# A change to a kernel

A Trainium2 kernel in raw Bass. Each change is traced through the code before it is run; then its result is given, and at the end why.

## The inputs

From the reference program:

~~~python
kernel_name = 'mk_conv_preact_d2_conv_nchw64_r2_44e20b'
~~~

The reference program's inputs, by name, type and shape:

~~~text
x: float32 [2, 32, 48, 48]
L0_conv_W1: float32 [16, 32]
L0_conv_b1: float32 [16]
L0_conv_a1: float32 [1]
L0_conv_W2: float32 [16, 32]
L0_conv_b2: float32 [16]
L0_conv_a2: float32 [1]
L0_conv_Wa: float32 [32, 32]
L0_conv_ba: float32 [32]
L0_conv_aa: float32 [1]
L0_conv_Wd: float32 [32, 32, 3, 3]
L0_conv_bd: float32 [32]
~~~

## The kernel

This version passes the check below. Parts that the changes do not touch are left out, as marked.

~~~python
from contextlib import ExitStack
import concourse.bass as bass
import concourse.mybir as mybir
import numpy as np
F32 = mybir.dt.float32
F32R = mybir.dt.float32r
ALU = mybir.AluOpType
ACT = mybir.ActivationFunctionType
AX = mybir.AxisListType
B, C, H, W = 2, 32, 48, 48
CR = C // 2
Q = H * W
HL, WL = H // 2, W // 2
L = HL * WL
HALF = L // 2
ROWS = 8
CHUNK = ROWS * W
NCH = Q // CHUNK
# ... lines 19 to 23 left out
TPC = 3
JW = W // TPC
NT = B * NCH * TPC
NG = B * NCH
# ... lines 28 to 30 left out
KP = WL + 1
PT = (HL + 2) * KP + 2
KROWS = 5
KB = 5
KEYS = [KROWS * KP] * 4 + [(HL - 4 * KROWS) * KP]
# ... lines 36 to 39 left out
COLS = 30
# ... lines 41 to 54 left out
BLOCKS = NCH + 2
TILE = ROWS * JW
SLOTS = TPC + 2
BLOCK = SLOTS * TILE
NEAR = 3
SHIFTS = [(0, 3), (-1, 3), (1, 2)]
IM2COL = len(SHIFTS) + 3
EMPTIES = {"mean": "dve", "bias_2": "dve", "bias_1": "dve", "bias_a": "dve", "conv2": "dve", "conv1": "dve", "emb": "dve", "ek": "act", "norm": "dve", "inorm": "dve", "zn": "act", "d1": "act",
           "d2": "dve"}
BEFORE = [
    ("xs", 0, (0,)), ("mean", 0, (0,)), ("weights", 0, (0,)), ("bias_2", 0, (0,)), ("conv2", 0, (0, 1)),
# ... lines 66 to 88 stand in the diff
    before = [(name, b, k) for name, b, parts in BEFORE for k in parts]
    starts = [(first + int(k * pace), name, b, k) for name, b, n, first, pace in SPREAD for k in range(n)]
    starts.sort(key=lambda job: job[0])
    gaps = {}
    for eng in ("pe", "act", "dve", "pool"):
        gaps[eng] = {}
# ... lines 95 to 103 stand in the diff
def sums_done(b, name, jb):
    return NSUMS * b + SUMS[name] + SUMS_EVERY[name] * jb + 1
def program(nc, x, params, dct, x1_copy, out):
    before, gaps, behind = side_jobs()
    steps = TPC * NG + BEGIN
    ordered = before + [job for s in range(steps) for n in range(3) for job in gaps["pe"].get((s, n), [])] + behind
# ... lines 110 to 116 left out
    def emptied(n):
        eng = emptier(plan[n])
        return eng, sum(emptier(job) == eng for job in plan[:n + 1])
    with ExitStack() as ctx:
        def sb(name, shape, dt=F32):
# ... lines 122 to 143 left out
        bias = sb("bias", [128, B, 3])
# ... lines 145 to 148 left out
        bd = sb("bd", [128, 2])
        bd6 = sb("bd6", [128, 1])
# ... lines 151 to 159 left out
        vh = sb("vh", [128, Q], F32R)
        vl = sb("vl", [128, Q], F32R)
        vr = sb("vr", [128, Q], F32R)
        v2 = sb("v2", [128, Q])
        wh = [sb(f"wh{b}", [128, L], F32R) for b in range(B)]
        wl = [sb(f"wl{b}", [128, L], F32R) for b in range(B)]
        wr = [sb(f"wr{b}", [128, L], F32R) for b in range(B)]
# ... lines 167 to 172 left out
        with ExitStack() as over:
# ... lines 174 to 180 left out
            mimg = tmp("mimg", [96, BLOCKS * BLOCK], F32R)
# ... lines 182 to 184 left out
            emb = tmp("emb", [128, HL * KP])
# ... lines 186 to 188 left out
        zn = sb("zn", [W, C, H])
        xr = [sb(f"xr{b}", [2 * H, C // 2 * W]) for b in range(B)]
        d1 = sb("d1", [2 * H, C // 2 * W])
# ... lines 192 to 201 left out
        s_vh = sems("match_high_in", NCH)
        s_vl = sems("match_low_in", NCH)
        s_vr = sems("match_ninth_in", NCH)
# ... lines 205 to 213 left out
        s_bd6 = sem("output_bias")
# ... lines 215 to 225 left out
        s_slant = sem("slanted")
        s_sign = sem("slope_signs")
        s_zero = sem("operands_zeroed")
        s_bd = sem("output_bias_in")
        s_apart = sems("odd_taps_zeroed")
# ... lines 231 to 236 left out
        s_xres = sems("x_plus_bias")
# ... lines 238 to 240 left out
        s_dup = sems("match_blocks_doubled")
        s_wimg = sems("ref_image")
# ... lines 243 to 245 left out
        s_sq = sems("squares")
        s_inv = sems("inverse_norms")
        s_wsc = sems("keys_scaled")
        s_whi = sems("keys_high")
        s_w = sems("keys_ready")
# ... lines 251 to 264 left out
        s_x1 = sems("x1_rows")
# ... lines 266 to 272 left out
        def F(ap):
            return ap.bitcast(F32)
# ... lines 275 to 280 left out
        def wait_emptied(eng, name, b, i):
            who, count = emptied(misc_no[name, b, i])
            eng.wait_ge(s_free[who], count)
        def group(eng, name, b, i):
            n = misc_no[name, b, i]
            eng.wait_ge(s_mf, n + 1)
            return bank(n)
        def strided(ap, start, *dims):
            return bass.AP(ap.tensor, ap.offset + start, [list(ap.ap[0])] + [list(d) for d in dims])
        def ninth(eng, n, low, t):
            at = match_rows_at(1 + SHIFTS[2][0], t + 2, 0)
            return eng.dma_start(F(vr[CR * n:CR * (n + 1), CHUNK * t:CHUNK * (t + 1)]),
                                 F(mimg[64 + low:64 + low + CR, at:at + CHUNK]))
        def patches_in(eng, images):
            for g in range(NCH):
                for landed in (s_vh[g], s_vl[g], s_vr[g]):
                    eng.wait_ge(landed, 48 * images)
        def place_free(eng):
            eng.wait_ge(s_mf, misc_no["ek", B - 1, 1] + 1)
            patches_in(eng, B)
            eng.wait_ge(s_wim[B - 1], 16 * IM2COL)
        def perform(jobs, handlers):
            for name, b, i in jobs:
                if name in handlers:
                    handlers[name](b, i)
        def x1(b):
            return v2[x1_rows(b), :]
        def x1_rows(b):
            return slice(2 * C * b, 2 * C * b + C)
# ... lines 310 to 314 left out
        def keys_at(tile, row, n, shift=0):
            at = (row + 1) * KP + 1 + shift
            return nt[:, tile, at:at + n]
        def queries(src, t, jb):
            at = CHUNK * t + TILE * jb
            return src[:, at:at + TILE]
        def match_rows_at(slot, blk, row):
            return BLOCK * blk + TILE * slot + JW * row
# ... lines 323 to 332 left out
        def add_pair(eng, k, which):
            place, dr = place_of(k)
            at = (dr + 1) * KP + 1
            dst = nt[:, COLS + 2 * (k % 2) + which, :]
# ... lines 337 to 341 left out
        def store(eng, b, i, t):
            wait_emptied(eng, "d2", b, i)
            dst = out[b].rearrange("(g p t) k l -> g t k p l", g=2, t=2)
            eng.dma_start(dst[i, t], res[b][H * t:H * (t + 1), CHUNK * i:CHUNK * (i + 1)]
                          .rearrange("k (p l) -> k p l", l=W)).then_inc(s_out, 16)
        def copied_by_act(k, blk):
            return blk % 2 or k >= NG - LAG and blk == KB - 1
        def wait_copied(eng, m):
            k, blk = m // KB, m % KB
            early, late = min(k, NG - LAG), max(k - (NG - LAG), 0)
            if copied_by_act(k, blk):
                eng.wait_ge(s_ya, 2 * early + 3 * late + blk // 2 + 1)
            else:
                eng.wait_ge(s_yd, 3 * early + 2 * late + blk // 2 + 1)
        @block.sync
        def _(sp):
            def load_x(b, quarters):
                src = x[b].rearrange("c h w -> c (h w)")
                for r in quarters:
                    sp.dma_start(x4[b][C * r:C * (r + 1), :],
                                 src[:, QUARTER * r:QUARTER * (r + 1)]).then_inc(s_x4[b], 16)
            def im2col(image, at, row, size, full, last, cols, done):
                pitch = image.shape[1]
                for k, (dx, n) in enumerate(SHIFTS):
                    src = image[32 * k:32 * k + CR, at + dx:at + dx + size]
                    src = bass.AP(src.tensor, src.offset, [[pitch, CR], [row, n], [1, size]])
                    dst = full[3 * CR * k:3 * CR * k + n * CR, cols]
                    sp.dma_start(dst, src).then_inc(done, 16)
                at = at + 2 * row + SHIFTS[2][0]
                src = image[64:64 + CR, at:at + size]
                for n in range(3):
                    sp.dma_start(last[CR * n:CR * (n + 1), cols], src).then_inc(done, 16)
            def ref_patches(b):
                sp.wait_ge(s_const, 6)
                sp.wait_ge(s_wimg[b], 2)
                if b:
                    sp.wait_ge(s_w[b - 1], 2)
                im2col(wimg, 1, WL, L, wim, wim8, slice(0, L), s_wim[b])
            def match_patches(b, t):
                part = 1 if t + 2 < NEAR else 2
                sp.wait_ge(s_before[b], part)
                sp.wait_ge(s_after[b], part)
                if b:
                    sp.wait_ge(s_sc, TPC * (NCH * (b - 1) + t + 1))
                pitch = mimg.shape[1]
                for low, dst, done in ((0, vh, s_vh[t]), (CR, vl, s_vl[t])):
                    for k, (dx, n) in enumerate(SHIFTS):
# ... lines 389 to 395 stand in the diff
                wait_emptied(sp, "emb", b, 1)
                if b:
                    sp.wait_ge(s_mf, misc_no["ek", b - 1, 1] + 1)
                for n in range(4):
                    size = HL // 4 * KP
                    for q in range(4):
                        sp.dma_start(emb[C * n:C * (n + 1), size * q:size * (q + 1)],
                                     emq[C * q:C * (q + 1), size * n:size * (n + 1)]).then_inc(s_emb[b], 16)
            def output_weights():
                sp.wait_ge(s_wdin, 1)
                for u in range(2):
                    for v in range(2):
                        for si in range(u + 1):
                            for sj in range(v + 1):
                                tap = 3 * (0 if si else u + 1) + (0 if sj else v + 1)
                                k, n = C * (2 * u + v), C * (2 * si + sj)
                                sp.dma_start(wdf[k:k + C, n:n + C],
                                             params[0:C, P_WD + C * tap:P_WD + C * (tap + 1)]).then_inc(s_wdin, 16)
            def row_after(b):
                for jb in range(TPC):
                    sp.wait_ge(s_pn, TPC * NCH * b + jb + 1)
                    if b:
                        sp.wait_ge(s_add, sums_done(b - 1, "z5", jb))
                    sp.dma_start(nt[0:128 - JW, DOWN0 + jb, :], nt[JW:128, P0 + jb, :]).then_inc(s_down0[jb], 16)
            def row_before(b):
                for jb in range(TPC):
                    sp.wait_ge(s_pn, TPC * (NCH * (b + 1) - 1) + jb + 1)
                    if b:
                        sp.wait_ge(s_add, sums_done(b - 1, "z0", jb))
                    sp.dma_start(nt[JW:128, UP5 + jb, :], nt[0:128 - JW, P5 + jb, :]).then_inc(s_up5[jb], 16)
            load_x(0, range(2))
            load_x(1, range(4))
            sp.dma_start(b1[:, :], bass.AP(params.tensor, params.offset + P_B1, [[0, 6], [NP, CR], [1, 2]])).then_inc(s_b1, 16)
            output_weights()
            for b in range(B):
                sp.dma_start(bd[x1_rows(b), :], params[64:64 + C, P_BD:P_BD + 2]).then_inc(s_bd, 16)
# ... lines 432 to 444 stand in the diff
            row_before(0)
            row_after(1)
            match_patches(1, 3)
            embedding(1)
            match_patches(1, 4)
            match_patches(1, 5)
# ... lines 451 to 457 stand in the diff
                pairs = x1_copy[b].rearrange("(p t) (h w) -> t h p w", t=2, w=W)
                for t in range(2):
                    dst = xr[b][H * t:H * (t + 1), :].rearrange("h (p w) -> h p w", w=W)
                    sp.dma_start(dst, pairs[t]).then_inc(s_xr[b], 16)
            for i in range(2):
                store(sp, 0, i, 0)
                store(sp, 0, i, 1)
            for i in range(2):
                store(sp, B - 1, i, 0)
            sp.wait_ge(s_out, 16 * 4 * B)
        @block.gpsimd
        def _(pool):
# ... lines 470 to 479 left out
            for blk, row in ((0, 0), (BLOCKS - 1, ROWS - 1)):
                at = match_rows_at(1, blk, row)
                link(pool.memset(F(strided(mimg[:, :], at, (TILE, TPC), (1, JW))), 0.0))
            link(pool.memset(F(strided(mimg[32:64, :], match_rows_at(0, 0, 0), (BLOCK, BLOCKS), (JW, ROWS))), 0.0))
            at = match_rows_at(TPC + 1, 0, 0) + JW - 1
            pool.memset(F(strided(mimg[64:96, :], at, (BLOCK, BLOCKS), (JW, ROWS))), 0.0).then_inc(s_const, 2)
# ... lines 486 to 493 left out
            def pooled(b, _):
                pool.wait_ge(s_x4[b], 16 * 4)
                v = x4[b][:, :].rearrange("p (i u j v) -> p i u j v", u=2, j=WL, v=2)
                if b:
                    pool.wait_ge(s_mf, misc_no["conv2", b - 1, 1] + 1)
# ... lines 499 to 501 left out
                pool.tensor_tensor(x2[:, :].rearrange("p (i j) -> p i j", j=WL), v[:, :, 0, :], v[:, :, 1, :],
                                   ALU.add).then_inc(s_x2[b], 1)
# ... lines 504 to 508 left out
            def mean(b, _):
                inverse_root(gm[b][:, :], mhalf[:, :], s_var[b], s_root[b])
            def squares(b, _):
                pool.wait_ge(s_const, 6)
                pool.wait_ge(s_wimg[b], 2)
                if b:
                    pool.wait_ge(s_mf, misc_no["norm", b - 1, 0] + 1)
                n = L + 2 * WL
                src = wimg[32:64, 0:n]
                pool.tensor_tensor(sq[32:64, 1:1 + n], src, src, ALU.mult).then_inc(s_sqp[b], 1)
# ... lines 519 to 521 left out
                pool.tensor_tensor(sv, sv, sq[0:96, 1 + 2 * WL:1 + 2 * WL + L], ALU.add).then_inc(s_sv[b], 1)
# ... lines 523 to 527 left out
            def inverse_norms(b, _):
                wait_emptied(pool, "norm", b, 0)
                pool.tensor_tensor(nrm[:, 6:12], nrm[:, 0:6], mhalf[0:96, 0:1].to_broadcast([96, 6]),
                                   ALU.pow).then_inc(s_inv[b], 1)
                pool.wait_ge(s_inv[b], 1)
            def pair(k, which):
                if k >= 2:
# ... lines 535 to 543 stand in the diff
                                   nt[:, one, (row1 + 1) * KP + 1:(row1 + 1) * KP + 1 + n],
                                   nt[:, other, (row2 + 1) * KP + 1:(row2 + 1) * KP + 1 + n],
                                   ALU.add).then_inc(s_add, 1)
                pool.wait_ge(s_add, sums_done(b, name, jb))
                if name in TURNED and jb and (b < B - 1 or name != "z5"):
                    pair(NCH * b + TURNED.index(name), jb - 1)
            def wrapped_sums(b, jb):
                for n in (2 * jb, 2 * jb + 1):
                    name, at = ("z5", "z0")[n // TPC], n % TPC
# ... lines 553 to 556 left out
                    else:
                        pool.wait_ge(s_up5[at], 16 * (b + 1))
                        total(b, "z0", at, PAIR0[b] + at, 0, PAIR0[b] + at, 0, UP5 + at, -1, HL)
            def row_sums(g, jb):
# ... lines 561 to 563 left out
                pool.wait_ge(s_pn, TPC * g + jb + 1)
                if t == 1:
                    total(b, "pair0", jb, PAIR0[b] + jb, -1, P0 + jb, -1, P1 + jb, 0, HL + 1)
                elif t == 2:
                    pool.wait_ge(s_down0[jb], 16 * (b + 1))
                    total(b, "z1", jb, P0 + jb, 0, PAIR0[b] + jb, -1, P2 + jb, 1, HL)
                elif t == 3:
                    if b and jb == 0:
                        pool.wait_ge(s_zt, KB * (NCH * (b - 1) + 5))
                        pool.memset(nt[:, P1:P5, 0:KP], 0.0).then_inc(s_edge, 1)
                        pool.wait_ge(s_edge, b)
                    total(b, "pair2", jb, P2 + jb, -1, P2 + jb, -1, P3 + jb, 0, HL + 1)
                    total(b, "z2", jb, P1 + jb, -1, P2 + jb, 0, P1 + jb, -1, HL)
                elif t == 4:
                    total(b, "z3", jb, P2 + jb, -1, P2 + jb, -1, P4 + jb, 1, HL)
                elif t == 5:
                    total(b, "pair4", jb, P4 + jb, -1, P4 + jb, -1, P5 + jb, 0, HL + 1)
                    total(b, "z4", jb, P3 + jb, -1, P4 + jb, 0, P3 + jb, -1, HL)
# ... lines 582 to 588 stand in the diff
            output_weights()
            pool.wait_ge(s_wd, 1)
            for s in range(steps):
                if s < NT:
                    row_sums(s // TPC, s % TPC)
                if s >= TPC * NCH and s // TPC % NCH == 0:
                    wrapped_sums(s // TPC // NCH - 1, s % TPC)
# ... lines 596 to 599 left out
        def _(pe):
# ... lines 601 to 613 left out
            def mean(b, _):
# ... lines 615 to 620 left out
            def bias_2(b, _):
# ... lines 622 to 624 left out
            def bias_1(b, _):
                pe.wait_ge(s_wb1[b], 1)
                o = misc("bias_1", b, 0)
                nc.tensor.matmul(o[0:96, 0:1], wb1[b][0:C, 0, :], gm[b][0:C, 0:1], start=True, stop=True).then_inc(s_mf, 1)
            def bias_a(b, _):
                pe.wait_ge(s_wsf[b], 1)
                o = misc("bias_a", b, 0)
                nc.tensor.matmul(o[:, 0:1], wsf[:, :], gm[b][0:C, 0:1], start=True, stop=True).then_inc(s_mf, 1)
            def conv2(b, i):
# ... lines 634 to 641 left out
            def conv1(b, i):
# ... lines 643 to 647 left out
            def embed(b, i):
# ... lines 649 to 656 left out
            def embed_turned(b, i):
# ... lines 658 to 660 left out
                for k, blk in enumerate(range(4) if i == 0 else range(4, 5)):
                    n, at = KEYS[blk], KROWS * KP * blk
# ... lines 663 to 665 left out
            def norm(b, _):
# ... lines 667 to 673 left out
            def inverse_norms(b, i):
                pe.wait_ge(s_inv[b], 1)
                o = misc("inorm", b, i)
                for n in range(3):
                    last = nc.tensor.matmul(o[:, 96 * n:96 * (n + 1)],
                                            nrm[:, 6 + 3 * i + n:7 + 3 * i + n].to_broadcast([96, 128]), ident[0:96, 0:96],
                                            start=True, stop=True)
                last.then_inc(s_mf, 1)
# ... lines 682 to 695 stand in the diff
                last.then_inc(s_sc, 1)
            def turn(k, blk):
                b = k // NCH
                n, r = KEYS[blk], KROWS * blk
                m = KB * k + blk
                if blk == 0:
                    if k < NG - 2:
                        pe.wait_ge(s_pair, 2 * (k + 1))
                    else:
                        pe.wait_ge(s_other, 2 * (k - NG + 3))
# ... lines 706 to 714 left out
                first, second = COLS + 2 * (k % 2), COLS + 2 * (k % 2) + 1
# ... lines 716 to 721 left out
            def values(k, blk):
                b, n = k // NCH, KEYS[blk]
                wait_copied(pe, KB * k + blk)
                if blk == 0:
                    if k % NCH == 0:
                        wait_emptied(pe, "ek", b, 1)
# ... lines 728 to 733 left out
            def x1_turned(b, i):
                part = x1_rows(b)
                pe.wait_ge(s_xd[b], i + 1)
                o = misc("zn", b, i)
                for k in range(16):
                    at = W * (16 * i + k)
                    last = nc.tensor.transpose(o[0:W, C * k:C * (k + 1)], xd[part, at:at + W], ident[part, part])
                last.then_inc(s_mf, 1)
            def cosine_w(b, i):
                pe.wait_ge(s_cos, 16)
                wait_emptied(pe, "zn", b, 2)
# ... lines 745 to 759 left out
            handlers = {"idle": identities, "mean": mean, "bias_2": bias_2, "bias_1": bias_1, "bias_a": bias_a, "conv2": conv2, "conv1": conv1,
# ... lines 761 to 809 left out
        def _(act):
            def zeros():
                act.wait_ge(s_const, 2)
                def zero(dst, done):
                    shape = list(dst.shape)
                    one = strided(ones[0:shape[0], :], 0, *[(0, n) for n in shape[1:]])
                    nc.scalar.activation(dst, one, ACT.Copy, scale=0.0).then_inc(done, 1)
                zero(nt[:, 0:COLS, 0:KP], s_tiles)
                zero(nt[:, 0:COLS, PT - KP - 2:], s_tiles)
                zero(strided(nt[:, 0, :], KP, (PT, DOWN0), (KP, HL)), s_tiles)
                for b in range(B):
                    zero(wr[b][:, :], s_zero)
                zero(vr[:, :], s_zero)
            def match_high(b, i):
# ... lines 824 to 830 stand in the diff
                    act.wait_ge(s_msp[b], i - 1)
                nc.scalar.activation(mhi[:, i % 2, :], mst[:, i % 2, :], ACT.Copy, scale=lows[0:96, 0:1]).then_inc(s_mhi[b], 1)
# ... lines 833 to 839 stand in the diff
                dims = (BLOCK, n), (JW, ROWS), (1, JW - 1)
                nc.scalar.activation(strided(mimg[64:96, :], match_rows_at(TPC + 1, first, 0), *dims),
                                     F(strided(mimg[64:96, :], match_rows_at(1, first, 0) + 1, *dims)),
                                     ACT.Copy).then_inc(s_after[b], 1)
            def ninth_taps(b, t):
                act.wait_ge(s_zero, 3)
                act.wait_ge(s_after[b], 1 if t + 2 < NEAR else 2)
                for n, low in enumerate((0, CR, 0)):
                    ninth(nc.scalar, n, low, t).then_inc(s_vr[t], 16)
# ... lines 849 to 856 stand in the diff
                wait_emptied(act, ("bias_1", "bias_2", "bias_a")[which], b, 0)
                if k >= 2:
                    wait_emptied(act, *convs[k - 2])
                nc.scalar.activation(slanted[0:rows, k % 2, :], o[0:rows, 0:HALF], ACT.Identity,
                                     bias=sbias[0:rows, b, which:which + 1],
                                     scale=par[0:rows, P_A1 + which:P_A1 + which + 1]).then_inc(s_slant, 1)
            def embed_turned(b, i):
                o = group(act, "ek", b, i)
                n, first, blocks = (KEYS[0], 0, 4) if i == 0 else (KEYS[4], 4, 1)
# ... lines 866 to 868 left out
            def squares(b, _):
# ... lines 870 to 876 left out
            def keys_high(b, i):
                if b == 0:
                    act.wait_ge(s_zero, 3)
                cols = slice(HALF * i, HALF * (i + 1))
                act.wait_ge(s_wsc[b], i + 1)
                nc.scalar.activation(wh[b][:, cols], wim[:, cols], ACT.Copy).then_inc(s_whi[b], 1)
                wait_emptied(act, "inorm", b, i)
                nc.scalar.activation(wr[b][0:48, cols], wim8[0:48, cols], ACT.Copy).then_inc(s_whi[b], 1)
            def exp(t):
                g, jb = t // TPC, t % TPC
# ... lines 887 to 889 left out
                if g >= NCH:
                    act.wait_ge(s_zt, KB * (g - NCH + 1))
                nc.scalar.activation(strided(nt[:, tile_of(g, jb), :], KP + 1, (KP * HL // 2, 2), (KP, HL // 2), (1, WL)),
                                     strided(scores_of(t)[:, 0, :], 0, (512, 2), (WL, HL // 2), (1, WL)), ACT.Exp,
                                     bias=negm[:, t % 2:t % 2 + 1], accum_out=psm[:, t % 2:t % 2 + 1]).then_inc(s_ex, 1)
# ... lines 895 to 899 left out
            def sums_copied(k, blk):
# ... lines 901 to 904 left out
                else:
                    act.wait_ge(s_mf, misc_no["norm", B - 1, 0] + 1)
                nc.scalar.activation(strided(yf[0:n, blk, :], 0, (1, TPC), (W, ROWS), (TPC, JW)), planes(sums_bank(m), n),
                                     ACT.Copy).then_inc(s_ya, 1)
            def x1_turned(b, i):
                if i == 0:
                    if b:
                        act.wait_ge(s_mf, misc_no["d1", b - 1, 1] + 1)
# ... lines 913 to 917 left out
            def x1_normalise(b, i):
# ... lines 919 to 923 left out
                rows, cols = x1_rows(b), slice(Q // 3 * i, Q // 3 * (i + 1))
                nc.scalar.activation(xd[rows, cols], x1(b)[:, cols], ACT.Identity, bias=mv2[rows, 2:3],
                                     scale=mv2[rows, 3:4]).then_inc(s_xd[b], 1)
            def cosine_w(b, i):
                if emptier(("d1", b, i)) != "act":
                    return
                o = group(act, "d1", b, i)
# ... lines 931 to 937 stand in the diff
                        "x1n": x1_normalise, "zn": x1_turned, "d1": cosine_w}
            for r in (2, 3):
                src = x[0].rearrange("c h w -> c (h w)")
                nc.scalar.dma_start(x4[0][C * r:C * (r + 1), :],
                                    src[:, QUARTER * r:QUARTER * (r + 1)]).then_inc(s_x4[0], 16)
            nc.scalar.dma_start(par[0:96, :], params[0:96, :]).then_inc(s_par, 16)
            nc.scalar.dma_start(par[96:128, 0:P_A1], params[0:C, 0:P_A1]).then_inc(s_par, 16)
# ... lines 945 to 969 left out
        def _(dve):
# ... lines 971 to 978 left out
            def statistics(b, _):
# ... lines 980 to 982 left out
                if b:
                    dve.wait_ge(s_mf, misc_no["mean", b - 1, 0] + 1)
                link(nc.vector.bn_aggr(mv[:, :], bnst[:, :, :]))
                nc.vector.scalar_tensor_tensor(out=mv[:, 1:2], in0=mv[:, 0:1], scalar=mv[:, 0:1], in1=mv[:, 1:2],
                                               op0=ALU.mult, op1=ALU.add).then_inc(s_stat[b], 1)
            def mean(b, _):
# ... lines 989 to 1013 left out
            def weights(b, _):
# ... lines 1015 to 1046 left out
            def edges(image, row, rows, ready):
                nc.vector.memset(strided(image[32:64, :], row, (row, rows)), 0.0).then_inc(ready, 1)
                nc.vector.memset(strided(image[64:96, :], 1, (row, rows)), 0.0).then_inc(ready, 1)
            def prelu(name, b, i, rows, which, dst):
# ... lines 1051 to 1054 left out
                nc.vector.scalar_tensor_tensor(out=dst, in0=o[0:rows, 0:HALF].rearrange("p (h w) -> p h w", w=w),
                                               scalar=bias[0:rows, b, which:which + 1],
                                               in1=slanted[0:rows, k % 2, :].rearrange("p (h w) -> p h w", w=w),
                                               op0=ALU.add, op1=ALU.max).then_inc(s_free["dve"], 1)
            def ref_image(b, i):
# ... lines 1060 to 1063 left out
                at = WL + 1 + HALF * i
                prelu("conv2", b, i, 96, 1, wimg[:, at:at + HALF].rearrange("p (h w) -> p h w", w=WL))
                if i == 1:
                    wait_emptied(dve, "conv2", b, 1)
                    edges(wimg[:, WL:], WL, HL, s_wimg[b])
            def match_rows(b, i):
                if i >= 2:
                    dve.wait_ge(s_msp[b], i - 1)
                elif b:
                    dve.wait_ge(s_msp[b - 1], ROWS - 1 + i)
                rows = mst[:, i % 2, :].rearrange("p (h w) -> p h w", w=W)
                prelu("conv1", b, i, 96, 0, rows)
            def match_image(b, i):
# ... lines 1077 to 1080 left out
                if b:
                    wait_emptied(dve, "conv1", b, i)
# ... lines 1083 to 1087 left out
                rows = mst[:, i % 2, :].rearrange("p (j t w) -> p j t w", j=TPC, w=JW)
                nc.vector.tensor_tensor(strided(mimg[:, :], match_rows_at(1, 1, i), (TILE, TPC), (BLOCK, HALF // W), (1, JW)),
                                        rows, high, ALU.subtract).then_inc(s_msp[b], 1)
                if i == ROWS - 1:
                    dve.wait_ge(s_msp[b], ROWS)
                    rows = (TILE, TPC), (1, TILE - JW)
                    nc.vector.tensor_copy(strided(mimg[:, :], match_rows_at(1, 0, 1), *rows),
# ... lines 1095 to 1104 stand in the diff
                                      F(strided(mimg[32:64, :], match_rows_at(TPC, first, 0), *dims))).then_inc(s_before[b], 1)
            def embed(b, i):
# ... lines 1107 to 1112 stand in the diff
            def keys_scaled(b, i):
                dve.wait_ge(s_wim[b], 16 * IM2COL)
                o = group(dve, "inorm", b, i)
                cols = slice(HALF * i, HALF * (i + 1))
                nc.vector.scalar_tensor_tensor(out=wim[:, cols], in0=wim[:, cols], scalar=kscale[:, :],
                                               in1=o[:, 0:HALF], op0=ALU.mult, op1=ALU.mult).then_inc(s_wsc[b], 1)
                nc.vector.scalar_tensor_tensor(out=wim8[0:48, cols], in0=wim8[0:48, cols], scalar=kscale[0:48, :],
                                               in1=o[0:48, 0:HALF], op0=ALU.mult, op1=ALU.mult).then_inc(s_free["dve"], 1)
            def keys_low(b, i):
                wait_emptied(dve, "inorm", b, i)
                dve.wait_ge(s_wsc[b], i + 1)
                dve.wait_ge(s_whi[b], 2 * (i + 1))
                cols = slice(HALF * i, HALF * (i + 1))
                link(nc.vector.tensor_tensor(wl[b][:, cols], wim[:, cols], F(wh[b][:, cols]), ALU.subtract))
                low = slice(2 * CR, 3 * CR)
                nc.vector.tensor_tensor(wr[b][low, cols], wim8[low, cols], F(wr[b][low, cols]),
                                        ALU.subtract).then_inc(s_w[b], 1)
# ... lines 1130 to 1137 left out
            def sums_copied(k, blk):
# ... lines 1139 to 1142 left out
                else:
                    dve.wait_ge(s_mf, misc_no["norm", B - 1, 0] + 1)
                nc.vector.tensor_copy(strided(yf[0:n, blk, :], 0, (1, TPC), (W, ROWS), (TPC, JW)),
                                      planes(sums_bank(m), n)).then_inc(s_yd, 1)
            def last_sum(at):
                b, n = B - 1, KP * HL - 1
                dve.wait_ge(s_add, sums_done(b, "z4", TPC - 1))
                dve.wait_ge(s_up5[at], 16 * B)
                dst = nt[:, PAIR0[b] + at, KP + 1:KP + 1 + n]
                nc.vector.tensor_tensor(dst, dst, nt[:, UP5 + at, 1:1 + n], ALU.add).then_inc(s_last, 1)
            def last_pair(k):
                dve.wait_ge(s_zt, KB * (k - 1))
                if k == NG - 2:
                    dve.wait_ge(s_add, sums_done(B - 1, "z5", TPC - 1))
                else:
                    dve.wait_ge(s_last, TPC)
                for which in range(2):
                    add_pair(nc.vector, k, which).then_inc(s_other, 1)
            def finish(k, si):
                b, t = k // NCH, ZT[k % NCH]
                if si == 0:
# ... lines 1164 to 1170 stand in the diff
                tap = strided(yt[2 * C * si:2 * C * (si + 1), k % 2, :], 0, (W, rows), (1, W))
                nc.vector.scalar_tensor_tensor(out=image, in0=tap, scalar=1.0 / 6.0, in1=image, op0=ALU.mult,
# ... lines 1173 to 1184 stand in the diff
            def x1_deviation(b, _):
                variance(x1_rows(b), bnst2, mv2, s_var2[b])
            def x1_centre(b, _):
                rows = x1_rows(b)
                dve.wait_ge(s_root2[b], 1)
                nc.vector.tensor_scalar(mv2[rows, 2:3], mv2[rows, 0:1], mv2[rows, 3:4], -1.0, ALU.mult,
                                        ALU.mult).then_inc(s_nb, 1)
            def x1_normalise(b, i):
# ... lines 1193 to 1197 left out
                rows, cols = x1_rows(b), slice(Q // 3 * i, Q // 3 * (i + 1))
                nc.vector.tensor_scalar(xd[rows, cols], x1(b)[:, cols], mv2[rows, 0:1], mv2[rows, 3:4], ALU.subtract,
                                        ALU.mult).then_inc(s_xd[b], 1)
            def cosine_w(b, i):
# ... lines 1202 to 1204 left out
                dve.wait_ge(s_mf, misc_no["d2", b - 1, 1] + 1)
                nc.vector.tensor_copy(d1[:, CHUNK * i:CHUNK * (i + 1)], o[0:2 * H, 0:CHUNK]).then_inc(s_free["dve"], 1)
            def result(b, i):
                if i == 0:
                    dve.wait_ge(s_xr[b], 16 * 2)
                o = group(dve, "d2", b, i)
                cols = slice(CHUNK * i, CHUNK * (i + 1))
                nc.vector.tensor_tensor(res[b][:, cols], o[0:2 * H, 0:CHUNK], xr[b][:, cols],
                                        ALU.add).then_inc(s_free["dve"], 1)
            handlers = {"xs": statistics, "mean": mean, "weights": weights, "wst": embed_weights,
# ... lines 1215 to 1228 stand in the diff
                if s + 1 == FILL:
                    inverse_sum(s)
                if s + 1 < NT:
                    maximum(s + 1)
                if s + 1 < FILL:
                    inverse_sum(s)
                perform(gaps["dve"].get((s, 0), []), handlers)
# ... lines 1236 to 1240 left out
                    inverse_sum(s + 1)
                if k >= 0 and j == 0:
                    sums_copied(k, 0)
                perform(gaps["dve"].get((s, 1), []), handlers)
                if k >= 0 and j == 1:
# ... lines 1246 to 1263 stand in the diff
            join_taps(B - 1, 2)
            x1_statistics(B - 1, 4)
            x1_statistics(B - 1, 5)
            perform(behind, handlers)
def kernel(**inputs):
# ... lines 1269 to 1275 left out
        rows = slice(32 * r, 32 * (r + 1))
# ... lines 1277 to 1296 left out
~~~

## The check

Each version is built for the chip and then run in the instruction-level simulator with its race detector on. The run must end, and the outputs must be finite and agree with the reference within bounds. A version can fail by a data race, a semaphore race, a deadlock, NaN or inf, wrong values, a read of memory that it has not written, or a refusal by the build. The simulator fills memory that was never written with NaN and refuses most reads of bytes that still belong to an earlier tile.

## Change 1, to the kernel above

~~~diff
--- before.py
+++ after.py
@@ -66,23 +66,22 @@
     ("squares", 0, (0,)), ("bias_1", 0, (0,)), ("conv1", 0, (0, 1)), ("match", 0, (0,)), ("xs", 1, (0,)),
     ("conv1", 0, (2,)), ("match", 0, (1,)), ("conv1", 0, (3,)), ("match", 0, (2,)), ("conv1", 0, (4,)), ("match", 0, (3,)),
     ("conv1", 0, (5,)), ("match", 0, (4,)), ("norm", 0, (0,)), ("conv1", 0, (6,)), ("match", 0, (5,)),
-    ("conv1", 0, (7,)), ("match", 0, (6, 7)), ("ninth", 0, (0, 1, 2)), ("inorm", 0, (0, 1)), ("keys", 0, (0, 1)),
-    ("mean", 1, (0,))]
+    ("conv1", 0, (7,)), ("match", 0, (6, 7)), ("inorm", 0, (0, 1)), ("mean", 1, (0,)), ("dup", 0, (0,)), ("keys", 0, (0, 1)),
+    ("after", 0, (0,)), ("ninth", 0, (0, 1, 2)), ("weights", 1, (0,))]
 SPREAD = [
-    ("wst", 0, 1, 0, 1), ("bias_a", 0, 1, 1, 1), ("weights", 1, 1, 1, 1), ("emb", 0, 2, 2, 1), ("ninths", 0, 3, 4, 4),
-    ("bias_2", 1, 1, 4, 1), ("conv2", 1, 2, 5, 1), ("bias_1", 1, 1, 7, 1), ("squares", 1, 1, 8, 1),
-    ("conv1", 1, 8, 9, 3.5), ("match", 1, 8, 11, 3.5),
-    ("norm", 1, 1, 14, 1), ("ek", 0, 2, 28, 2), ("inorm", 1, 2, 25, 3.5), ("keys", 1, 2, 40, 3),
-    ("wst", 1, 1, 46, 1), ("bias_a", 1, 1, 47, 1), ("residual", 0, 1, 33, 1),
-    ("emb", 1, 2, 51, 3), ("ek", 1, 2, 80, 2), ("residual", 1, 1, 66, 1),
+    ("wst", 0, 1, 0, 1), ("bias_2", 1, 1, 0, 1), ("bias_1", 1, 1, 0, 1), ("conv2", 1, 2, 1, 1), ("bias_a", 0, 1, 3, 1),
+    ("emb", 0, 2, 6, 1), ("conv1", 1, 8, 4, 3), ("match", 1, 8, 4, 3), ("squares", 1, 1, 9, 1), ("dup", 1, 1, 26, 1),
+    ("after", 1, 1, 27, 1), ("norm", 1, 1, 20, 1), ("ek", 0, 2, 30, 1), ("residual", 0, 1, 36, 1), ("residual", 1, 1, 37, 1),
+    ("inorm", 1, 2, 42, 3), ("keys", 1, 2, 45, 3), ("wst", 1, 1, 57, 1), ("bias_a", 1, 1, 61, 1), ("emb", 1, 2, 65, 3),
+    ("ek", 1, 2, 85, 3),
     ("stats", 0, 6, 98, 1), ("deviation", 0, 1, 105, 1), ("centre", 0, 1, 119, 1), ("x1n", 0, 3, 121, 3)]
 CLASSES = [2, 3, 4, 5, 0, 1]
 NTAIL = 6
 BEHIND_PE = {
-    "act": {"conv2": 1, "conv1": 1, "emb": 1, "ek": 1, "zn": 1, "d1": 1, "match": 2},
-    "dve": {"mean": 2, "bias_2": 2, "bias_1": 2, "bias_a": 2, "conv2": 2, "conv1": 2, "emb": 2, "norm": 2,
-            "inorm": 2, "keys": 1, "match": 1, "d1": 2, "d2": 2},
-    "pool": {"mean": 3, "norm": 3, "squares": 1, "deviation": 1}}
+    "act": {"conv2": 1, "conv1": 1, "emb": 1, "ek": 1, "match": 7, "after": 5},
+    "dve": {"bias_2": 1, "bias_1": 1, "bias_a": 1, "conv2": 3, "conv1": 3, "emb": 3, "norm": 2, "inorm": 2, "keys": 2,
+            "match": 4, "dup": 4},
+    "pool": {"norm": 3, "squares": 1, "deviation": 1}}
 def stages(b, *names):
     return [(name, b, i) for name, n in names for i in range(n)]
 def side_jobs():
@@ -95,9 +94,9 @@
         for at, name, b, k in starts:
             at += BEHIND_PE.get(eng, {}).get(name, 0)
             gaps[eng].setdefault(divmod(at, 3), []).append((name, b, k))
-    behind = stages(1, ("deviation", 1)) + stages(0, ("zn", 3), ("d1", 2))
-    behind += stages(1, ("x1n", 3)) + stages(0, ("d2", 2)) + [("idle", 1, 8)] + stages(1, ("zn", 3)) + [("idle", 1, 4)]
-    behind += stages(1, ("d1", 2)) + [("idle", 1, 2)] + stages(1, ("d2", 2))
+    behind = stages(1, ("deviation", 1)) + stages(0, ("zn", 3)) + [("idle", 1, 3)] + stages(0, ("d1", 2))
+    behind += stages(1, ("x1n", 3)) + [("d2", 0, 0)] + stages(1, ("zn", 3)) + [("d2", 0, 1), ("idle", 1, 2)]
+    behind += stages(1, ("d1", 2), ("d2", 2))
     return before, gaps, behind
 def emptier(job):
     return "dve" if job == ("d1", B - 1, 1) else EMPTIES[job[0]]
@@ -389,7 +388,8 @@
                         src = F(mimg[32 * k + low:32 * k + low + CR, :])
                         src = bass.AP(src.tensor, src.offset + match_rows_at(1 + dx, t, 0), [[pitch, CR], [BLOCK, n], [1, CHUNK]])
                         sp.dma_start(F(dst[3 * CR * k:3 * CR * k + n * CR, CHUNK * t:CHUNK * (t + 1)]), src).then_inc(done, 16)
-                if b:
+                if b or t >= NCH // 2:
+                    sp.wait_ge(s_zero, 3)
                     for n, low in enumerate((0, CR, 0)):
                         ninth(sp, n, low, t).then_inc(s_vr[t], 16)
             def embedding(b):
@@ -432,13 +432,19 @@
             for b in range(B):
                 sp.dma_start(x1(b), x[b].rearrange("c h w -> c (h w)")).then_inc(s_xin[b], 16)
             sp.dma_start(cosm[:, :], dct).then_inc(s_cos, 16)
+            sp.wait_ge(s_zero, 3)
+            for b in range(B):
+                odd = v2[2 * C * b + C:2 * C * (b + 1), :]
+                sp.dma_start(odd, F(vr[128 - C:128, :])).then_inc(s_apart[b], 16)
             ref_patches(0)
-            for t in range(NCH):
+            for t in range(4):
                 match_patches(0, t)
             sp.wait_ge(s_tiles, NTILE_EDGES)
             sp.wait_ge(s_blank, 1)
             row_after(0)
             embedding(0)
+            match_patches(0, 4)
+            match_patches(0, 5)
             ref_patches(1)
             for t in range(3):
                 match_patches(1, t)
@@ -451,7 +457,7 @@
             for b in range(B):
                 if b:
                     row_before(b)
-                sp.wait_ge(s_x1[b], 3)
+                sp.wait_ge(s_x1[b], 6)
                 sp.dma_start(x1_copy[b], x1(b)).then_inc(s_x1out[b], 16)
                 sp.wait_ge(s_x1out[b], 16)
                 place_free(sp)
@@ -535,9 +541,6 @@
                     pool.wait_ge(s_zt, KB * (k - 1))
                 add_pair(nc.gpsimd, k, which).then_inc(s_pair, 1)
                 pool.wait_ge(s_pair, 2 * k + which + 1)
-            def odd_taps(b, _):
-                pool.memset(v2[2 * C * b + C:2 * C * (b + 1), :], 0.0).then_inc(s_apart[b], 1)
-                pool.wait_ge(s_apart[b], 1)
             def total(b, name, jb, dst, to, one, row1, other, row2, rows):
                 n = KP * rows - 1
                 pool.tensor_tensor(nt[:, dst, (to + 1) * KP + 1:(to + 1) * KP + 1 + n],
@@ -582,7 +585,7 @@
             def deviation(b, i):
                 rows = x1_rows(b)
                 inverse_root(mv2[rows, :], mhalf[rows, :], s_var2[b], s_root2[b])
-            handlers = {"xs": pooled, "mean": mean, "squares": squares, "norm": inverse_norms, "residual": odd_taps, "deviation": deviation}
+            handlers = {"xs": pooled, "mean": mean, "squares": squares, "norm": inverse_norms, "deviation": deviation}
             zeros()
             shifted_tiles()
             perform(before, handlers)
@@ -682,14 +685,16 @@
             def scores(t):
                 g, jb = t // TPC, t % TPC
                 b, i = g // NCH, g % NCH
-                if i == 0 and jb == 0:
-                    pe.wait_ge(s_w[b], 2)
                 if t > 1:
                     pe.wait_ge(s_ex, t - 1 if t < FILL else t)
                 passes = ((vh, wh, s_vh[i]), (vh, wl, s_vh[i]), (vl, wh, s_vl[i]), (vr, wr, s_vr[i]))
                 for n, (m, w, landed) in enumerate(passes):
                     if jb == 0:
                         pe.wait_ge(landed, 48 * (b + 1))
+                        if i == 0 and n == 0:
+                            pe.wait_ge(s_whi[b], 3)
+                        if i == 0 and n == 1:
+                            pe.wait_ge(s_w[b], 2)
                     for h in range(2):
                         last = nc.tensor.matmul(scores_of(t)[:, h, 0:HALF], queries(m, i, jb), w[b][:, HALF * h:HALF * (h + 1)],
                                                 start=n == 0, stop=n == 3)
@@ -824,7 +829,6 @@
                 if b:
                     if i == ROWS - 1:
                         after(b, 1)
-                        after(b, 2)
                     return
                 wait_emptied(act, "conv1", b, i)
                 if i >= 2:
@@ -833,7 +837,6 @@
                 if i == ROWS - 1:
                     act.wait_ge(s_msp[b], ROWS)
                     after(b, 1)
-                    after(b, 2)
             def after(b, part):
                 act.wait_ge(s_dup[b], part)
                 first, n = ((0, NEAR), (NEAR, BLOCKS - NEAR))[part - 1]
@@ -849,8 +852,8 @@
             def residual(b, _):
                 act.wait_ge(s_xin[b], 16)
                 act.wait_ge(s_bd6, b + 1)
-                part = x1_rows(b)
-                nc.scalar.activation(v2[part, :], v2[part, :], ACT.Identity, bias=bd6[part, 0:1]).then_inc(s_xres[b], 1)
+                first = strided(x1(b), 0, (W, H))
+                nc.scalar.activation(first, first, ACT.Identity, bias=bd6[x1_rows(b), 0:1]).then_inc(s_xres[b], 1)
             def slant(name, b, i, rows, which):
                 o = group(act, name, b, i)
                 k = convs.index((name, b, i))
@@ -931,7 +934,7 @@
                 if b:
                     act.wait_ge(s_mf, misc_no["d2", b - 1, 1] + 1)
                 nc.scalar.activation(d1[:, CHUNK * i:CHUNK * (i + 1)], o[0:2 * H, 0:CHUNK], ACT.Copy).then_inc(s_free["act"], 1)
-            handlers = {"match": match_high, "ninth": ninth_taps, "ninths": lambda b, i: ninth_taps(b, 3 + i), "residual": residual, "conv2": lambda b, i: slant("conv2", b, i, 96, 1),
+            handlers = {"match": match_high, "after": lambda b, i: after(b, 2), "ninth": ninth_taps, "residual": residual, "conv2": lambda b, i: slant("conv2", b, i, 96, 1),
                         "conv1": lambda b, i: slant("conv1", b, i, 96, 0),
                         "emb": lambda b, i: slant("emb", b, i, 128, 2),
                         "ek": embed_turned, "squares": squares, "keys": keys_high,
@@ -1095,10 +1098,12 @@
                                           F(strided(mimg[:, :], match_rows_at(1, NCH, 0), *rows))).then_inc(s_dup[b], 1)
                     dve.wait_ge(s_dup[b], 1)
                     columns_before(b, 0, NEAR)
-                    nc.vector.tensor_copy(strided(mimg[:, :], match_rows_at(1, BLOCKS - 1, 0), *rows),
-                                          F(strided(mimg[:, :], match_rows_at(1, 1, 1), *rows))).then_inc(s_dup[b], 1)
-                    dve.wait_ge(s_dup[b], 2)
-                    columns_before(b, NEAR, BLOCKS - NEAR)
+            def match_doubled(b, _):
+                rows = (TILE, TPC), (1, TILE - JW)
+                nc.vector.tensor_copy(strided(mimg[:, :], match_rows_at(1, BLOCKS - 1, 0), *rows),
+                                      F(strided(mimg[:, :], match_rows_at(1, 1, 1), *rows))).then_inc(s_dup[b], 1)
+                dve.wait_ge(s_dup[b], 2)
+                columns_before(b, NEAR, BLOCKS - NEAR)
             def columns_before(b, first, n):
                 dims = (BLOCK, n), (JW, ROWS), (1, JW - 1)
                 nc.vector.tensor_copy(strided(mimg[32:64, :], match_rows_at(0, first, 0) + 1, *dims),
@@ -1107,6 +1112,10 @@
                 if b and i == 0:
                     dve.wait_ge(s_emb[b - 1], 16 * 16)
                 prelu("emb", b, i, 128, 2, strided(emq[:, :], HL // 2 * KP * i, (KP, HL // 2), (1, WL)))
+            def output_bias(b, _):
+                dve.wait_ge(s_bd, 16 * B)
+                nc.vector.tensor_scalar_mul(bd6[x1_rows(b), :], bd[x1_rows(b), 0:1], 1.0 / 6.0).then_inc(s_bd6, 1)
+                dve.wait_ge(s_bd6, b + 1)
             def norms(b, _):
                 o = group(dve, "norm", b, 0)
                 nc.vector.tensor_scalar_max(nrm[:, 0:6], o[0:96, 0:6], NORM_EPS ** 2).then_inc(s_free["dve"], 1)
@@ -1164,7 +1173,7 @@
                     dve.wait_ge(s_mb, KB * (k + 1))
                     if k % NCH == 0:
                         dve.wait_ge(s_xres[b], 1)
-                        dve.wait_ge(s_apart[b], 1)
+                        dve.wait_ge(s_apart[b], 16)
                 rows = ROWS - 1 if si and t == NCH - 1 else ROWS
                 both = v2[2 * C * b:2 * C * (b + 1), :]
                 image = strided(both, W * (t + si), (W * NCH, rows), (1, W))
@@ -1173,12 +1182,14 @@
                                                op1=ALU.add).then_inc(s_fin, 1)
                 dve.wait_ge(s_fin, 2 * k + si + 1)
             def join_taps(b, part):
-                first, n = CLASSES[2 * part], 2
-                dims = (W * NCH, ROWS), (W, n), (1, W - 1)
-                even = strided(x1(b), W * first + 1, *dims)
-                odd = strided(v2[2 * C * b + C:2 * C * (b + 1), :], W * first, *dims)
-                nc.vector.tensor_tensor(even, even, odd, ALU.add).then_inc(s_x1[b], 1)
-                dve.wait_ge(s_x1[b], part + 1)
+                for n in range(2):
+                    t = CLASSES[2 * part + n]
+                    dims = (W * NCH, ROWS), (1, W - 1)
+                    even = strided(x1(b), W * t + 1, *dims)
+                    odd = strided(v2[2 * C * b + C:2 * C * (b + 1), :], W * t, *dims)
+                    nc.vector.scalar_tensor_tensor(out=even, in0=even, scalar=bd6[x1_rows(b), 0:1], in1=odd, op0=ALU.add,
+                                                   op1=ALU.add).then_inc(s_x1[b], 1)
+                    dve.wait_ge(s_x1[b], 2 * part + n + 1)
             def x1_statistics(b, i):
                 rows = strided(x1(b), W * CLASSES[i], (W * NCH, ROWS), (1, W))
                 link(nc.vector.bn_stats(bnst2[x1_rows(b), i, :], rows))
@@ -1215,14 +1226,11 @@
                         "bias_2": lambda b, i: biases("bias_2", b, 96, 1),
                         "bias_1": lambda b, i: biases("bias_1", b, 96, 0),
                         "bias_a": lambda b, i: biases("bias_a", b, 128, 2),
-                        "conv2": ref_image, "conv1": match_rows, "match": match_image, "emb": embed, "norm": norms,
+                        "conv2": ref_image, "conv1": match_rows, "match": match_image, "dup": match_doubled, "emb": embed, "norm": norms,
                         "inorm": keys_scaled, "keys": keys_low, "stats": x1_statistics, "deviation": x1_deviation,
-                        "centre": x1_centre, "x1n": x1_normalise, "d1": cosine_w, "d2": result}
+                        "residual": output_bias, "centre": x1_centre, "x1n": x1_normalise, "d1": cosine_w, "d2": result}
             constants()
             perform(before, handlers)
-            for b in range(B):
-                dve.wait_ge(s_bd, 16 * B)
-                nc.vector.tensor_scalar_mul(bd6[x1_rows(b), :], bd[x1_rows(b), 0:1], 1.0 / 6.0).then_inc(s_bd6, 1)
             maximum(0)
             for s in range(steps):
                 k, j = divmod(s - BEGIN, TPC)
@@ -1246,18 +1254,20 @@
                     sums_copied(k, 2)
                 if k >= 0 and j == 2 and not copied_by_act(k, KB - 1):
                     sums_copied(k, KB - 1)
+                if k == NG - 3 and j == 1:
+                    last_pair(NG - 2)
+                if k == NG - 3 and j == 2:
+                    last_sum(0)
+                if k == NG - 2 and j < 2:
+                    last_sum(j + 1)
+                if k == NG - 2 and j == 2:
+                    last_pair(NG - 1)
                 if k >= 1 and j == 2 and (k - 1) % NCH in (2, 4, 5):
                     b, part = (k - 1) // NCH, ((k - 1) % NCH - 1) // 2
                     join_taps(b, part)
                     if b == B - 1:
                         x1_statistics(b, 2 * part)
                         x1_statistics(b, 2 * part + 1)
-                if k == NG - 3 and j == 1:
-                    last_pair(NG - 2)
-                if k == NG - 2:
-                    last_sum(j)
-                if k == NG - 2 and j == 2:
-                    last_pair(NG - 1)
                 perform(gaps["dve"].get((s, 2), []), handlers)
             finish(NG - 1, 0)
             finish(NG - 1, 1)
~~~

### Trace

1. Hunks in order.
- `BEFORE`/`SPREAD`/`BEHIND_PE`: new jobs `dup`, `after`; `ninths` gone; `weights` 1 moves into `BEFORE`; job steps and `misc` bank order shift.
- `behind`: `d2` 0 is interleaved with `zn` 1.
- `match_patches`: SP issues `ninth` for b=0, t≥3, behind `s_zero` 3; `vr`, `s_vr`.
- SP main: DMA from `vr[96:128]` into the odd rows of `v2`, `s_apart` +16; patches 4, 5 move behind `embedding(0)`.
- `s_x1` wait 3→6.
- Pool: `odd_taps` and its handler removed.
- `scores`: the `s_w` wait is split into `s_whi` 3 (pass 0) and `s_w` 2 (pass 1).
- ACT: `after(b, 2)` becomes a job; `residual` touches column 0 only; handlers.
- DVE: `match_doubled`, `output_bias`; `finish` waits `s_apart` 16; `join_taps` becomes two `scalar_tensor_tensor` with `bd6`; `bd6` loop removed; `last_sum`/`last_pair` move.

2. Zero source. The SP DMA reads `F(vr[128 - C:128, :])`, partitions 96..127. `zero(vr[:, :], s_zero)` writes them; it is the third increment after the two on `wr[b]`, and `sp.wait_ge(s_zero, 3)` needs all three. Does `ninth` overwrite them? It writes `CR * n` to `CR * (n + 1)`, n=0..2: partitions 0..47. Shapes are [32, 2304] on both sides, float32 on both, so no cast. Closed by the `s_zero` wait.

3. Destination. Odd rows are 32:64 (b=0) and 96:128 (b=1); `x1(b)` loads rows 0:32 and 64:96. Disjoint. `finish` waits `s_apart[b]` 16 at k=0 and k=6, one DMA per semaphore. `join_taps` follows on DVE. Whether `s_apart` is used elsewhere lies in omitted lines.

4. `s_vr` count. b=0: t=0,1,2 from ACT `ninth_taps`, t=3,4,5 from SP (`t >= NCH // 2` = 3); three DMAs each, 48. b=1: SP, 96. `scores` waits `48 * (b + 1)`. The b=1 DMAs sit behind `s_sc` of the b=0 scores, so early completions cannot fill the 48. For t=3 `part` = 2 and SP has waited `s_after[0]` 2. Counts agree.

5. Can `match_patches(0, 1)` (part 2, since 1+2 is not below 3) be met? DVE order in `BEFORE`: `match` 7, `inorm`, `mean` 1, `dup`: `s_dup[0]`→2, `s_before[0]`→2. ACT: `keys` 0,1, then `after(0, 2)`. `keys_high` needs `s_wsc[0]`, from DVE `keys_scaled`, which needs `s_wim[0]` from `ref_patches(0)`, issued on SP before the patches. DVE `keys_low` comes after `dup` and needs only ACT `keys_high`. No cycle.

6. `match_doubled` reads `match_rows_at(1, 1, 1)`, written by `match_image`; `dve.wait_ge(s_msp[b], ROWS)` in i=7 precedes it on the same queue. For b=1, `match` 7 starts at 4+21=25, DVE +4 = 29; `dup` 26+4 = 30, after it. ACT: `match` 7 at 32, `after` at 27+5 = 32; the sort is on the unshifted 25 < 27, so `after(1, 1)` comes first. The write-after-read waits on `mimg` in `match_image` (1077–1087) are omitted.

7. `scores`, pass 0 reads `wh[b]` in both halves. `keys_high` increments `s_whi`: wh half 0 (1), `wr` half 0 (2), wh half 1 (3), `wr` half 1 (4). Could 3 be reached without wh half 1? The Trainium skill, "PSUM — Partial Sum Buffer", states that the ScalarE queue is strict FIFO; the third increment belongs to the wh half-1 copy. `keys_low` only reads `wh`. Passes 1 and 3 read `wl`, `wr` behind `s_w[b]` 2, and `keys_low(b, 1)` waited `s_whi` 4. This one holds.

8. SP deadlock at `embedding(0)` before patch 4? `emb` 0 runs on PE at 6, 7 and DVE at 9, 10, i.e. steps 2–3. Scores for g=4 start at step 11. `row_after(0)` needs `s_pn` 3, early. No printed line there needs patch 4. For b=1: DVE `keys` at 47 and 50 (steps 15, 16), ACT at 45, 48; `scores(18)` comes later. `emb` 1 on DVE at 68, 71 (steps 22, 23); `embedding(1)` follows `match_patches(1, 3)`, which needs `s_sc` 12, and `row_after(1)`, `s_pn` 21. Patch (1,4) is needed at step 29; `ek` 1 at 85 is step 28, behind `embedding(1)`. Consistent in the printed lines.

9. Bias. `output_bias` runs on DVE at 36, 37; ACT `residual` waits `s_bd6` b+1; each write is waited on before the next. `strided(x1(b), 0, (W, H))` is column 0 of 48 rows. `join_taps` covers columns 1..47 of rows t+6r, r=0..7; `CLASSES` over parts 0..2 gives 2,3 / 4,5 / 0,1, all 48 rows. Every element gets `bd6` once; addition order is immaterial. `s_x1[b]` runs 1..6 for parts in order. Parts: (k−1)%6 = 2,4,5 gives 0, 1, 2 ((5−1)//2 = 2) for b=0; for b=1, k reaches 11, giving parts 0, 1, and `join_taps(B - 1, 2)` ends it. SP waits 6. Values agree.

10. Legality of the new instruction. `nc.vector.scalar_tensor_tensor(out=even, in0=even, scalar=bd6[x1_rows(b), 0:1], in1=odd, ...)`: b=0 has `in0` at partition 0, scalar at 0, `in1` at 32; b=1 has 64, 64, 96. All three are SBUF (`v2`, `bd6` from `sb`). The Trainium skill, "VectorE: DVE Perf Modes", says the compiler back end compares the start partitions of SBUF inputs of `tensor_tensor` and `scalar_tensor_tensor` and refuses a mismatch (NCC_IBIR297). Does that refuse it? The removed `tensor_tensor(even, even, odd, ALU.add)` had the same 0/32 mismatch and built, so that check, as worded, does not bind this build path. What is new is the pointer scalar. The same page's trn2 hang needs a later Vector instruction with no wait; `dve.wait_ge(s_x1[b], 2 * part + n + 1)` follows each. Its `hold_next` case, scalar and `in1` in different quadrants, only holds the next instruction. A builder refusal stays possible but is not shown by printed lines.

11. Moved `last_sum(0)` at k=9, j=2. It waits `sums_done(1, "z4", 2)` and `s_up5[0]` 32. `row_sums(11, 2)` runs on Pool at s=35 after `s_pn` 36; `row_before(1)` needs `s_pn` 34 and, on SP, `place_free` and `s_x1[0]` 6, given at k=6. With `steps = 36 + BEGIN`, k=9, j=2 is s = BEGIN+29. `s_pn` 36 must not depend on later DVE work: `inverse_sum(s + 1)` reaches 35 at s=34. `last_pair(NG - 2)` at k=9, j=1 already waits for `z5` of b=1, which Pool computes after `z4` (s≥36), so `z4` is met one step earlier. `last_sum(0)` overwrites `PAIR0[1]` + 0; the readers are `z1` totals, earlier than `z4`. `s_last` reaches 3 at k=10, j=1, before `last_pair(11)`. Closed by the earlier `z5` wait.

12. `behind`. `d2` (0,0), `zn` 1 ×3, `d2` (0,1), `d1` 1. ACT `x1_turned(1, 0)` waits `d1` (0,1) on PE, earlier. `d1` (1,i) waits `misc_no["d2", 0, 1] + 1`, which is before it in PE order. `result(0, 0)` needs `s_xr[0]`, issued by SP after `s_x1[0]`. The removed offsets for `zn`, `d1`, `d2` concern no `SPREAD` job. Bank reuse in `misc` is omitted.

13. Shared buffers under the new order. `weights` 1 and `conv2` 1 come earlier; `wimg`, `wim` and weight buffers have guards partly in omitted lines. `keys_scaled(1)` waits `s_wim[1]`; `ref_patches(1)` waits `s_w[0]` 2 and sits behind patches (0,5). `match_image(1, ·)` starts on DVE at 8, step 2, while SP still reads `mimg` for patches 4, 5 of b=0, so it presumably writes only late; the deciding lines are omitted.

14. Weighing. No printed line gives a certain fault. The riskiest new access is the pass-0 read of `wh` in `scores`, closed by `pe.wait_ge(s_whi[b], 3)`, then the zero copy, closed by `sp.wait_ge(s_zero, 3)`. Open possibilities: a refusal of step 10's operands, a race or deadlock from step 13. The forecast is a pass, with moderate confidence.

Verdict before the run: it passes the check (chance of passing: 57 in 100).

### Result

The version failed with a data race.

~~~text
RaceCondition: Single-core race (core 0)
WRITE(wimg) without proper synchronization with prior op WRITE(wimg) which is DVE instruction #83, but this WRITE is only synchronized with DVE instructions through #82.
Prior Instruction I-2630 : DVE TensorScalarPtr wait:S[slanted]>=12 out=[dt.float32@wimg_set+313:[[626, 96], [1, 288]]] in=[dt.float32@pm_set:[[1024, 96], [1, 288]], dt.float32@bias_set+4:[[6, 96], [1, 1]], dt.float32@slanted_set+288:[[576, 96], [1, 288]]] op0=AluOpType.add reverse0=False op1=AluOpType.max reverse1=False apply_transpose=False is_tensor_scalar_addr=False is_scalar_tensor_tensor=True is_tensor_tensor_scan=False negate_second_output=False  update:S[misc_emptied_dve]++1
Current Instruction I-2632 : DVE Memset wait:S[misc_emptied_dve]>=21 out=[dt.float32@wimg_set+20080:[[626, 32], [24, 24]]] mode=Const constant=0  update:S[ref_image1]++1
~~~

## Trying a fix

The memset of `edges(wimg[:, WL:], ...)` waits `misc_emptied_dve` 21, but the `conv2` (1,1) write, DVE instruction #83, is unsynchronized. `BEFORE` gives 17 DVE emptyings; PE order adds `bias_2`, `bias_1`, `conv2` 0, `conv2` 1 (21), `bias_a` 0. On DVE, offset 3 puts `conv2` at 4 and 5, offset 1 puts `bias_a` at 4, so `bias_a` supplies count 21. The `"bias_a": 1` entry set it off. DVE must empty in PE order; offset 2 restores it without delaying `conv2`. Another wrong order stands in SP: patches 4 and 5 follow `embedding(0)`, which waits for `emb` 1 at DVE 10, while `match_image(1, 0)` at 8 rewrites `mimg`. Its left-out guard likely waits for those patches, a circular wait; they belong first.

~~~diff
--- before.py
+++ after.py
@@ -80,5 +80,5 @@
 BEHIND_PE = {
     "act": {"conv2": 1, "conv1": 1, "emb": 1, "ek": 1, "match": 7, "after": 5},
-    "dve": {"bias_2": 1, "bias_1": 1, "bias_a": 1, "conv2": 3, "conv1": 3, "emb": 3, "norm": 2, "inorm": 2, "keys": 2,
+    "dve": {"bias_2": 1, "bias_1": 1, "bias_a": 2, "conv2": 3, "conv1": 3, "emb": 3, "norm": 2, "inorm": 2, "keys": 2,
             "match": 4, "dup": 4},
     "pool": {"norm": 3, "squares": 1, "deviation": 1}}
@@ -438,5 +438,5 @@
                 sp.dma_start(odd, F(vr[128 - C:128, :])).then_inc(s_apart[b], 16)
             ref_patches(0)
-            for t in range(4):
+            for t in range(NCH):
                 match_patches(0, t)
             sp.wait_ge(s_tiles, NTILE_EDGES)
@@ -444,6 +444,4 @@
             row_after(0)
             embedding(0)
-            match_patches(0, 4)
-            match_patches(0, 5)
             ref_patches(1)
             for t in range(3):
~~~

At DVE offset 5 the sort places `conv2` 1 (start 2) before `bias_a` 0 (start 3), so count 21 again names the `wimg` write. The second `bias_a` lands at 63, before `emb` at 68. ACT needs the first bias at 7, after 5. Patches 4 and 5 need only jobs of `BEFORE`, so moving them forward adds no cycle. Left-out guards on weights and banks, and the moved tail sums, remain the risk; a pass is more likely than not. Chance of passing: 72 in 100.

The patched version passed the check.

The run confirms that the patched order passes the check; it was not run on a chip. The offset cures the reported fault. No run tested the patch move alone, so the circular wait stays unproven: "Its left-out guard likely waits for those patches" is a guess, and "Another wrong order stands in SP" says too much. The move gives up the change's placing of patches 4 and 5 behind `row_after(0)` and `embedding(0)`.

## Why change 1 failed

`emptied(n)` counts the jobs of `plan[:n + 1]` that one engine empties, so a wait for that count is sure to cover its named job only if the job is among that many first increments of `s_free["dve"]`; issuing the jobs in plan order is enough for that. This rule comes from the code. The lines that build `plan` are left out; that it follows the PE order is inferred from `ordered`, and the count of 21 in the message agrees. Before the change every DVE-emptied job had offset 2, which kept that order.

Chip harm from the reported pair is unsettled: the Trainium skill, "VectorE: DVE Perf Modes", measures read-after-write, not write-after-write, and by its model an output starting in another quadrant is held.

The trace in hindsight. No step compared DVE's job order with the order that `emptied` counts. Step 1 noted that "job steps and `misc` bank order shift". Step 12 looked only at "The removed offsets for `zn`, `d1`, `d2`", not at the offsets of the DVE-emptied `SPREAD` jobs, which changed from a uniform 2 to a mix of 1, 2 and 3. Step 13 came closest, "`weights` 1 and `conv2` 1 come earlier", but set `wimg` aside as having "guards partly in omitted lines". The deciding guard, `wait_emptied(dve, "conv2", b, 1)` before `edges`, is printed, as are `emptied` and `EMPTIES`.

A reader of `wait_emptied` has to see that it names a count and not a job. Step 14's "No printed line gives a certain fault" stopped short of adding the printed offsets. The refusal that step 10 left possible did not occur: the failing version, with the new `join_taps` in it, was built and reached the simulator. Steps 8 and 13 each held half of a further question, `embedding(0)` before patch 4 and `match_image(1, ·)` at DVE 8, ahead of `emb` at 9 and 10, but did not join them; the runs leave it open.

To carry over. When a change moves job starts or per-engine offsets and a semaphore's wait values are counted from one planned order, list every incrementing job in the order its engine really issues it and compare the two lists. One swap can let another job's increment meet the wait; it does harm where the waiter relies on the named job and nothing else orders the two.
